# A change to a kernel

A Trainium2 kernel in raw Bass. Each change is traced through the code before it is run; then its result is given, and at the end why.

## The inputs

From the reference program:

~~~python
kernel_name = 'mk_lm_tower_d2_tok_ids512_r4_1322f5'
~~~

The reference program's inputs, by name, type and shape:

~~~text
x: int32 [64, 128]
L0_tok_token_table: float32 [15, 128]
L0_tok_pos_table: float32 [1024, 128]
L0_tok_row_table: float32 [30, 64]
L0_tok_col_table: float32 [30, 64]
L0_tok_w_spatial: float32 [128, 128]
L0_tok_ln_gamma: float32 [128]
L0_tok_ln_beta: float32 [128]
L0_attn_Wq: float32 [128, 1024]
L0_attn_bq: float32 [1024]
L0_attn_Wk: float32 [128, 1024]
L0_attn_bk: float32 [1024]
L0_attn_Wv: float32 [128, 1024]
L0_attn_bv: float32 [1024]
L0_attn_Wp: float32 [1024, 128]
L0_attn_bp: float32 [128]
L0_ffn_router_w: float32 [11, 128]
L0_ffn_W1: float32 [6, 128, 341]
L0_ffn_b1: float32 [6, 341]
L0_ffn_W2: float32 [6, 341, 128]
L0_ffn_b2: float32 [6, 128]
L1_attn_input_proj: float32 [128, 1024]
L1_attn_output_proj: float32 [1024, 128]
L1_attn_a_log: float32 [16]
L1_attn_b_proj: float32 [1024, 16]
L1_attn_c_proj: float32 [1024, 16]
L1_attn_dt_proj: float32 [1024]
L1_attn_skip_proj: float32 [1024]
L1_attn_amplitudes_real: float32 [2]
L1_attn_amplitudes_imag: float32 [2]
L1_attn_rotation_angles: float32 [2, 2]
L1_attn_walk_hamiltonian: float32 [2, 2]
L1_ffn_ln1_g: float32 [128]
L1_ffn_ln1_b: float32 [128]
L1_ffn_ln2_g: float32 [128]
L1_ffn_ln2_b: float32 [128]
L1_ffn_wq: float32 [128, 128]
L1_ffn_bq: float32 [128]
L1_ffn_wk: float32 [128, 128]
L1_ffn_bk: float32 [128]
L1_ffn_wv: float32 [128, 128]
L1_ffn_bv: float32 [128]
L1_ffn_wo: float32 [128, 128]
L1_ffn_bo: float32 [128]
L1_ffn_router_w: float32 [128, 8]
L1_ffn_router_b: float32 [8]
L1_ffn_w1: float32 [8, 128, 512]
L1_ffn_b1: float32 [8, 512]
L1_ffn_w2: float32 [8, 512, 128]
L1_ffn_b2: float32 [8, 128]
~~~

## The kernel

This version passes the check below. Parts that the changes do not touch are left out, as marked.

~~~python
import math
from contextlib import ExitStack
import numpy as np
import concourse.bass as bass
from concourse import mybir
F32 = mybir.dt.float32
I32 = mybir.dt.int32
ALU = mybir.AluOpType
ACT = mybir.ActivationFunctionType
X = mybir.AxisListType.X
P = 128
LN_EPS = 1e-5
# ... lines 13 to 15 left out
HEADS = 8
# ... lines 17 to 19 left out
CHUNKS = -(-FFN_ROWS // P)
# ... lines 21 to 24 left out
DK = P // HEADS
MOE_E, MOE_F = 8, 512
MOE_C = MOE_F // P
TABLE_ROWS = 96
SCALE = 1.0 / math.sqrt(P)
# ... lines 30 to 38 left out
def constants(nb):
# ... lines 40 to 71 left out
    rows = np.zeros((P, CHUNKS * P))
# ... lines 73 to 84 left out
    where, at = {}, 0
# ... lines 86 to 89 left out
def wait(eng, sem, n, own=False):
    if isinstance(n, int):
        if n > 0:
            eng.wait_ge(sem, n)
        return
    value = eng.to_reg(n)
    if own:
        eng.wait_ge(sem, 1)
    eng.wait_ge(sem, value)
def at(start, n=1):
    return bass.ds(start, n)
def build(nc, io, out, nb, where):
# ... lines 102 to 106 left out
    sorted_x = nc.dram_tensor("sorted_x", (sorted_rows, P + 1), F32).ap()
    with ExitStack() as ctx:
        def sb(name, shape, dt=F32):
            return ctx.enter_context(nc.sbuf_tensor(name, shape, dt))
        def sem(name):
            return ctx.enter_context(nc.semaphore(name))
        bank = [ctx.enter_context(nc.psum_tensor(f"bank{k}", [P, 512], F32)) for k in range(8)]
        A, B, C, D, E = bank[0:2], bank[2:4], bank[4:6], bank[6], bank[7]
        con = sb("con", [P, n_const])
        def const(name, rows=P):
            a, w = where[name]
            return con[0:rows, a:a + w]
        ident = const("ident")
        H = sb("H", [P, nb, P])
        wide = sb("wide", [P, nb * (P + 1)])
        H2 = wide[:, 0:nb * P].rearrange("p (b d) -> p b d", d=P)
        named = wide[:].rearrange("p (b d) -> p b d", d=P + 1)
        neg_half = sb("neg_half", [P, 1])
        w1 = sb("w1", [P, MOE_E, MOE_F])
        w2 = sb("w2", [P, MOE_E, MOE_C, P])
        vec = sb("vec", [P, P])
        vecT = sb("vecT", [P, P])
# ... lines 129 to 143 stand in the diff
            taken[0] += n
            assert taken[0] <= 420
            return small[:, taken[0] - n:taken[0]]
        arena = sb("arena", [P, 12544])
        used = [0]
        def room(*shape):
            n = int(np.prod(shape))
            a = arena[:, used[0]:used[0] + n]
            used[0] += n
            assert used[0] <= 12544, used[0]
            if len(shape) == 2:
                return a.rearrange("p (a b) -> p a b", a=shape[0])
            if len(shape) == 3:
                return a.rearrange("p (a b c) -> p a b c", a=shape[0], b=shape[1])
            return a
# ... lines 159 to 168 left out
        mx, negm, rsum, rinv = piece(HEADS), piece(HEADS), piece(HEADS), piece(HEADS)
        st1, mv1, ve1, rs1 = piece(6), piece(2), piece(1), piece(1)
        st2, mv2, ve2, rs2, nb2 = piece(6), piece(2), piece(1), piece(1), piece(1)
        st3, mv3, ve3 = piece(6), piece(2), piece(1)
# ... lines 173 to 183 left out
        con_in, ids_in, proj_in, table_in, rows_in = (
            sem("con_in"), sem("ids_in"), sem("proj_in"), sem("table_in"), sem("rows_in"))
        wp_in, moe_in, ffn_in = sem("wp_in"), sem("moe_in"), sem("ffn_in")
        ids_out = sem("ids_out")
        zeroed, ids_ready, ids_placed = sem("zeroed"), sem("ids_ready"), sem("ids_placed")
        a_prep_pe, a_prep_dve, a_prep_act = sem("a_prep_pe"), sem("a_prep_dve"), sem("a_prep_act")
        bc_done, oh_ready, em_done, em_evac = (
            sem("bc_done"), sem("oh_ready"), sem("em_done"), sem("em_evac"))
        mv1_ready, rs1_ready, t1_ready, h_ready = (
            sem("mv1_ready"), sem("rs1_ready"), sem("t1_ready"), sem("h_ready"))
        mv2_ready, rs2_ready, xs_ready = sem("mv2_ready"), sem("rs2_ready"), sem("xs_ready")
        g_done, g_evac = sem("g_done"), sem("g_evac")
        xw_done, xw_evac = sem("xw_done"), sem("xw_evac")
        gw_done, gw_evac = sem("gw_done"), sem("gw_evac")
        u_done, u_evac = sem("u_done"), sem("u_evac")
        s_done, negmax, exp_done, p_ready = (
            sem("s_done"), sem("negmax"), sem("exp_done"), sem("p_ready"))
        pt_done, pt_evac = sem("pt_done"), sem("pt_evac")
        o_done, o_added, bp_added, mv3_ready, rs3_ready = (
            sem("o_done"), sem("o_added"), sem("bp_added"), sem("mv3_ready"), sem("rs3_ready"))
        vec_zero, vec_in, late_in = sem("vec_zero"), sem("vec_in"), sem("late_in")
        spin_ready, waves_ready = sem("spin_ready"), sem("waves_ready")
        xn_ready, tb_done, xt_evac = sem("xn_ready"), sem("tb_done"), sem("xt_evac")
        rt_pe, rt_dve, rt_act = sem("rt_pe"), sem("rt_dve"), sem("rt_act")
        up_done, gelu_done, hw_ready, down_done = (
            sem("up_done"), sem("gelu_done"), sem("hw_ready"), sem("down_done"))
        ot_ready, ott_done, ffn_added, mvs_ready, rs4_ready = (
            sem("ot_ready"), sem("ott_done"), sem("ffn_added"), sem("mvs_ready"), sem("rs4_ready"))
# ... lines 212 to 220 stand in the diff
        e_dve, e_pe, e_act = sem("e_dve"), sem("e_pe"), sem("e_act")
        empty_ready, emptied, scattered = sem("empty_ready"), sem("emptied"), sem("scattered")
        f_in = [sem(f"f_in{k}") for k in range(4)]
        f_out = [sem(f"f_out{k}") for k in range(4)]
        f_t, f_xt, f_w, f_u, f_g, f_d, f_y = (sem(f"f_{n}") for n in ("t", "xt", "w", "u", "g", "d", "y"))
        phase_done = [sem(f"phase_{c}_done") for c in "ABCDE"]
        stored = sem("stored")
        def half(t, h):
            return t.rearrange("p h d -> p (h d)")[:, 512 * h:512 * h + 512]
        def heads4(b, n=P):
            return b[:, 0:4 * n].rearrange("p (h d) -> p h d", h=4)
        def on(b):
            return not isinstance(b, int) or 0 <= b < nb
        def upto(n, most=nb):
            return min(n, most) if isinstance(n, int) else n
# ... lines 236 to 276 left out
        aq, ak, av, ao = room(P), room(P), room(P), room(P)
        router_w, router_b = room(MOE_E), room(MOE_E)
        used[0] = 0
        logits = room(nb, MOE_E)
        km, pts2 = room(HEADS, P), room(HEADS, P)
# ... lines 282 to 292 stand in the diff
        probs, count, cmp = room(nb, MOE_E), room(nb, MOE_E), room(nb, MOE_E)
        chosen, kept, final = room(nb, MOE_E), room(nb, MOE_E), room(nb, MOE_E)
        total, running, rank = room(nb, MOE_E), room(nb, MOE_E), room(nb, MOE_E)
        best, slot, total_p, dropped = room(nb), room(nb), room(nb), room(nb)
        slot_i = room(nb).bitcast(I32)
        by_tile = room(tiles, MOE_E)
        tile_e = room(tiles)
        table_i = room(tiles).bitcast(I32)
        filled, ends, starts, base = piece(8), piece(8), piece(8), piece(8)
        tile_x, tile_y = room(4, P + 1), room(4, P)
        tile_token = room(4).bitcast(I32)
# ... lines 304 to 309 left out
        def run_groups(eng, body, last, peeled=2):
# ... lines 311 to 336 left out
        def ontile(t):
            return not isinstance(t, int) or 0 <= t < tiles
        @block.sync
        def _(sp):
            sp.dma_start(grid[0].bitcast(I32)[:, 0:P], io["x"]).then_inc(ids_in, 16)
            sp.dma_start(con[:], io["constants"]).then_inc(con_in, 16)
            for k, n in enumerate("qkv"):
                sp.dma_start(raw[k].rearrange("p h d -> p (h d)"), io[f"L0_attn_W{n}"]).then_inc(proj_in, 16)
                sp.dma_start(raw_bias[k:k + 1, :], io[f"L0_attn_b{n}"].unsqueeze(0)).then_inc(proj_in, 16)
            for dst, n in ((amp[:, 0:2], "amplitudes_real"), (amp[:, 2:4], "amplitudes_imag"), (a_log, "a_log")):
                sp.dma_start(dst, io["L1_attn_" + n].partition_broadcast(P)).then_inc(late_in, 16)
            for dst, n in ((rot, "rotation_angles"), (walk, "walk_hamiltonian")):
                sp.dma_start(dst, io["L1_attn_" + n].rearrange("a b -> (a b)").partition_broadcast(P)).then_inc(late_in, 16)
            sp.wait_ge(zeroed, 2)
            sp.dma_start(table[0:VOCAB, :], io["L0_tok_token_table"]).then_inc(table_in, 16)
# ... lines 352 to 359 stand in the diff
            for r, a in ((0, io["L1_attn_dt_proj"].rearrange("(c p) -> c p", p=P)),
                         (8, io["L1_attn_skip_proj"].rearrange("(c p) -> c p", p=P)),
# ... lines 362 to 368 stand in the diff
            for k in range(3):
                sp.dma_start(ids_rows[k], grid[k][:, 0:P]).then_inc(ids_out, 16)
            sp.wait_ge(ids_out, 48)
            sp.dma_start(idrow[0:3, :, :], ids_rows).then_inc(ids_placed, 16)
            sp.dma_start(f1[:, 0:FFN_ROWS].rearrange("p (e f) -> p e f", e=FFN_E),
                         io["L0_ffn_W1"].rearrange("e d f -> d e f")).then_inc(ffn_in, 16)
            w2_rows = io["L0_ffn_W2"].rearrange("e f d -> (e f) d")
            sp.dma_start(f2[:, 0:15, :], w2_rows[0:15 * P, :].rearrange("(c p) d -> p c d", p=P)).then_inc(ffn_in, 16)
            sp.dma_start(f2[0:FFN_ROWS - 15 * P, 15, :], w2_rows[15 * P:FFN_ROWS, :]).then_inc(ffn_in, 16)
            sp.dma_start(fb2[:], io["L0_ffn_b2"]).then_inc(ffn_in, 16)
            sp.dma_start(w1[:], io["L1_ffn_w1"].rearrange("e d f -> d e f")).then_inc(moe_in, 16)
            sp.dma_start(w2[:], io["L1_ffn_w2"].rearrange("e (c f) d -> f e c d", c=MOE_C)).then_inc(moe_in, 16)
            sp.dma_start(b2[:], io["L1_ffn_b2"].rearrange("e d -> (e d)").partition_broadcast(P)
                         .rearrange("p (e d) -> p e d", e=MOE_E)).then_inc(moe_in, 16)
            sp.wait_ge(phase_done[0], 4)
            sp.dma_start(ip_raw, io["L1_attn_input_proj"].rearrange("d (c p) -> d c p", p=P)).then_inc(late_in, 16)
            sp.dma_start(op_raw, io["L1_attn_output_proj"].rearrange("(c p) d -> p c d", p=P)).then_inc(late_in, 16)
            sp.dma_start(bproj, io["L1_attn_b_proj"].rearrange("(c p) n -> p c n", p=P)).then_inc(late_in, 16)
            sp.dma_start(cproj, io["L1_attn_c_proj"].rearrange("(c p) n -> p c n", p=P)).then_inc(late_in, 16)
            sp.wait_ge(empty_ready, 1)
            sp.dma_start(sorted_x.rearrange("(p c) d -> p c d", p=P),
                         empty.unsqueeze(1).broadcast_to([P, tiles, P + 1])).then_inc(emptied, 16)
            sp.wait_ge(phase_done[1], 4)
            for dst, n in ((aq, "wq"), (ak, "wk"), (av, "wv"), (ao, "wo"), (router_w, "router_w")):
                sp.dma_start(dst, io["L1_ffn_" + n]).then_inc(dw_in, 16)
            sp.dma_start(router_b, io["L1_ffn_router_b"].partition_broadcast(P)).then_inc(dw_in, 16)
            with sp.Fori(0, groups) as g:
                sp.wait_ge(d_hadd, 4 * g + 4)
                sp.dma_start(out[at(4 * g, 4), :, :].rearrange("b t d -> t b d"),
                             H[:, at(4 * g, 4), :]).then_inc(stored, 16)
# ... lines 399 to 414 stand in the diff
            pool.drain().then_inc(empty_ready, 1)
            pool.memset(f1[:, FFN_ROWS:CHUNKS * P], 0.0)
            pool.memset(f2[:, 15, :], 0.0)
# ... lines 418 to 424 stand in the diff
                return pool.tensor_tensor(out, ve, neg_half[:], ALU.pow)
            def step(j, par):
                if on(j + 3):
                    wait(pool, t1_ready, j + 4)
                    pool.tensor_tensor(t2, t1, gamma, ALU.mult)
                    pool.drain()
                    pool.tensor_tensor(H[:, at(j + 3), :], t2.unsqueeze(1), beta.unsqueeze(1), ALU.add).then_inc(h_ready, 1)
# ... lines 432 to 435 left out
                if on(j + 2):
                    wait(pool, xs_ready, j + 2, own=True)
# ... lines 438 to 443 left out
                if on(j + 4):
                    wait(pool, mv1_ready, j + 5, own=True)
                    rsqrt(rs1, ve1, mv1).then_inc(rs1_ready, 1)
                if on(j - 2):
                    wait(pool, mv3_ready, j - 1, own=True)
# ... lines 449 to 452 left out
                    pool.tensor_tensor(mrstd[:, at(j - 2)], mv3[:, 0:1], rstd[:, at(j - 2)], ALU.mult).then_inc(rs3_ready, 1)
# ... lines 454 to 456 left out
            def group(g, par):
                if ongroup(g - 1):
                    wait(pool, mvs_ready, g, own=True)
                    pool.tensor_scalar(ve4, mv4[:, :, 1], LN_EPS, None, ALU.add)
                    pool.drain()
                    pool.tensor_tensor(rstd[:, at(4 * g - 4, 4)], ve4, neg_half[:].broadcast_to([P, 4]), ALU.pow)
# ... lines 463 to 465 left out
            run_groups(pool, group, groups + 1)
            finish(pool, 1)
            enter(pool, 2)
            finish(pool, 2)
            enter(pool, 3)
# ... lines 471 to 515 stand in the diff
            pool.wait_ge(emptied, 16)
            for b in range(nb):
                pool.indirect_dma_start(sorted_x, bass.IndirectOffsetOnAxis(ap=slot_i[:, b:b + 1], axis=0), named[:, b, :],
                                        None, bounds_check=sorted_rows - 1, oob_is_err=False).then_inc(scattered, 16)
            finish(pool, 4)
            pool.wait_ge(stored, 16 * groups)
            def tile(i, k):
                t = 4 * i + k
                if ontile(t - 1):
                    n = (k - 1) % 4
                    wait(pool, f_y, t, own=True)
                    pool.indirect_dma_start(out.rearrange("b t d -> (b t) d"),
                                            bass.IndirectOffsetOnAxis(ap=tile_token[:, n:n + 1], axis=0), tile_y[:, n, :], None,
                                            bounds_check=tokens - 1, oob_is_err=False,
                                            compute_op=ALU.add).then_inc(f_out[n], 16)
            run_tiles(pool, tile)
            for n in range(4):
                pool.wait_ge(f_out[n], 16 * len(range(n, tiles, 4)))
# ... lines 534 to 678 left out
        def router0(dve):
            lg, pr, sel = pl[0:nb, 0:11], pl[0:nb, 11:22], pl[0:nb, 22:33]
# ... lines 681 to 762 left out
        def _(dve):
# ... lines 764 to 803 left out
            for h in range(2):
                last = dve.tensor_copy(wq[:, :, 64 * h:64 * h + 64].rearrange("p h e -> p e h"),
                                       A[h][:].rearrange("p (e h) -> p e h", h=HEADS))
            dve.wait_ge(a_prep_pe, 4)
            dve.tensor_copy(vecT[:], D[:, 256:384])
            dve.tensor_copy(gs, D[:, 0:P])
            dve.tensor_copy(t2[:, 0:TABLE_ROWS], D[:, P:P + TABLE_ROWS])
            dve.drain().then_inc(a_prep_dve, 1)
            dve.wait_ge(a_prep_pe, 5)
            dve.wait_ge(table_in, 64)
# ... lines 814 to 820 stand in the diff
                return dve.bn_aggr(mv, st)
            def step(j, par):
                if on(j):
                    for h in range(2):
                        m = slice(4 * h, 4 * h + 4)
                        wait(dve, s_done, 2 * j + h + 1)
                        dve.tensor_reduce(mx[:, m], heads4(C[h]), X, ALU.max)
                        dve.drain()
                        wait(dve, exp_done, 2 * j + h - 1)
                        dve.tensor_scalar(negm[:, m], mx[:, m], -SCALE, None, ALU.mult).then_inc(negmax, 1)
                if on(j + 5):
                    wait(dve, bc_done, j + 6)
                    wait(dve, em_done, j + 4)
                    dve.tensor_scalar(onehot[0:TABLE_ROWS, (par + 1) % 2, :], D[0:TABLE_ROWS, P:2 * P],
                                      const("key", TABLE_ROWS), None, ALU.is_equal).then_inc(oh_ready, 1)
                if on(j + 3):
                    wait(dve, rs1_ready, j + 4)
                    wait(dve, h_ready, j + 3)
                    dve.tensor_scalar(t1, t0, mv1[:, 0:1], rs1, ALU.subtract, ALU.mult).then_inc(t1_ready, 1)
# ... lines 840 to 843 left out
                if on(j + 1):
                    wait(dve, g_done, j + 2)
                    wait(dve, gw_done, 2 * j + 2)
                    dve.tensor_copy(gs, D[:, 0:P]).then_inc(g_evac, 1)
                if on(j + 2):
                    wait(dve, rs2_ready, j + 2, own=True)
                    wait(dve, h_ready, j + 3)
                    stats(st2, mv2, H[:, at(j + 2), :]).then_inc(mv2_ready, 1)
# ... lines 852 to 902 left out
            def group(g, par):
                for c in range(CHUNKS):
# ... lines 905 to 911 left out
                    if c == 8 and ongroup(g - 1):
                        wait(dve, ott_done, g)
                        rows = group_rows(H, g - 1)
# ... lines 915 to 923 left out
                if ongroup(g):
                    wait(dve, ott_done, g)
                    wait(dve, down_done, 16 * g + 16)
                    dve.tensor_tensor(ot, D[:].rearrange("p (b d) -> p b d", b=4),
                                      b2w[:, at(4 * g, 4)].unsqueeze(2).broadcast_to([P, 4, P]), ALU.add).then_inc(ot_ready, 1)
# ... lines 929 to 932 left out
            def states(g, par):
                if ongroup(g):
                    normalize(g, par, cxn, ct_done).then_inc(cxn_ready, 1)
                if ongroup(g - 1):
                    wait(dve, cz_done, g)
                    z = (B, C)[(par + 1) % 2]
                    for k in range(2):
                        rows = H[:, at(4 * g - 4 + 2 * k, 2), :]
# ... lines 941 to 948 left out
            for h in range(2):
                dve.wait_ge(c_pe, 7 + h)
                dve.tensor_copy(hb[:, :, 8 * h:8 * h + 8].rearrange("p b n -> p n b"), B[h][:, 0:nh].rearrange("p (n b) -> p n b", b=nb))
            dve.drain().then_inc(c_dve, 1)
            for q in range(nb // 8):
                for h in range(2):
                    dve.wait_ge(c_pe, 10 + 2 * q + h)
                    rows = H[:, 8 * q + 4 * h:8 * q + 4 * h + 4, :]
                    dve.tensor_tensor(rows, rows, (A, B)[q % 2][h][:].rearrange("p (b d) -> p b d", b=4), ALU.add).then_inc(c_added, 1)
# ... lines 958 to 1010 stand in the diff
                    dve.reciprocal(rctx.unsqueeze(2), c4[:, :, DK:DK + 1])
                    dve.drain()
                    wait(dve, d_t3, j + 3)
                    dve.tensor_tensor(ctxs.rearrange("p (h n) -> p h n", h=HEADS), c4[:, :, 0:DK],
                                      rctx.unsqueeze(2).broadcast_to([P, HEADS, DK]), ALU.mult).then_inc(d_ctx, 1)
            run_steps(dve, attend, **D_STEPS)
            finish(dve, 3)
            enter(dve, 4)
            routing(dve)
            finish(dve, 4)
            def tile(i, k):
                t = 4 * i + k
                if ontile(t + 1):
                    n = (k + 1) % 2
                    e = dve.value_load(table_i[0:1, at(t + 1)], min_val=0, max_val=MOE_E - 1)
# ... lines 1026 to 1038 stand in the diff
            run_tiles(dve, tile)
        @block.scalar
        def _(act):
            act.wait_ge(spin_ready, 1)
            act.activation(waves, spin, ACT.Sin).then_inc(waves_ready, 1)
            for k, (w, src) in enumerate(((wk, B), (wv, C))):
# ... lines 1045 to 1050 left out
            def step(j, par):
                if on(j - 1):
                    wait(act, o_done, j - 1)
                    for h in range(2):
                        wait(act, pt_done, 2 * j + h - 1)
                        act.activation(half(pts, h), B[h][:], ACT.Copy).then_inc(pt_evac, 1)
                if on(j):
                    wait(act, p_ready, 2 * j)
                    for h in range(2):
                        wait(act, negmax, 2 * j + h + 1)
                        for k in range(4):
                            c = 4 * h + k
                            last = act.activation(prob[:, c, :], C[h][:, k * P:k * P + P], ACT.Exp, bias=negm[:, c:c + 1],
                                                  scale=SCALE, accum_out=rsum[:, c:c + 1])
                        last.then_inc(exp_done, 1)
                if on(j + 1):
                    wait(act, s_done, 2 * j + 2)
                    for h in range(2):
                        wait(act, gw_done, 2 * j + h + 3)
                        act.activation(half(gws, h), B[h][:], ACT.Copy).then_inc(gw_evac, 1)
# ... lines 1071 to 1080 left out
            def group(g, par):
                for c in range(CHUNKS):
# ... lines 1083 to 1085 left out
                    act.activation(hid[:, c % 4].rearrange("p b d -> p (b d)"), ring[c % 4][:], ACT.Gelu,
                                   bias=fb1[:, c:c + 1]).then_inc(gelu_done, 1)
# ... lines 1088 to 1103 left out
            def states(g, par):
                if ongroup(g):
                    wait(act, cz_done, g - 1)
                    wait(act, ct_done, g + 1)
                    act.activation(cxt[:, par].rearrange("p b d -> p (b d)"), A[par][:], ACT.Copy).then_inc(cxt_evac, 1)
                if ongroup(g - 1):
                    wait(act, c_added, g, own=True)
# ... lines 1111 to 1123 left out
            act.preload_act_table(ACT.Exp)
            def attend(j, par):
                def exponentials(h):
                    wait(act, d_neg, 2 * j + h + 1)
                    for k in range(4):
                        c = 4 * h + k
# ... lines 1130 to 1149 stand in the diff
                    wait(act, d_wl, j - 3)
                    parts = [k for k, o in enumerate((2, -3, -6)) if on(j + o)]
                    a, b = min(parts), max(parts) + 1
                    if b - a != len(parts):
                        for k in parts:
                            act.activation(turned[:, k, :], A[0][:, k * P:k * P + P], ACT.Copy)
                    else:
                        act.activation(turned[:, a:b, :].rearrange("p a b -> p (a b)"), A[0][:, a * P:b * P], ACT.Copy)
# ... lines 1158 to 1173 stand in the diff
                if ontile(t + 1):
                    wait(act, f_u, t)
                    wait(act, f_t, t + 2)
                    act.activation(tile_xT[:, (k + 1) % 2, :], A[(k + 1) % 2][:, 0:P], ACT.Copy).then_inc(f_xt, 1)
                if ontile(t):
                    wait(act, f_d, t - 1)
                    wait(act, f_u, t + 1)
                    for c in range(MOE_C):
                        last = act.activation(tile_h[:, k % 2, c, :], B[k % 2][:, c * P:c * P + P], ACT.Gelu,
                                              bias=tile_b1[:, k % 2, c:c + 1])
# ... lines 1184 to 1186 left out
        def _(pe):
            pe.wait_ge(con_in, 16)
            pe.wait_ge(proj_in, 96)
            for r, dst in enumerate((A, B, C)):
                for h in range(2):
                    pe.matmul(dst[h][:], const("centre"), half(raw[r], h), start=True, stop=False)
                    last = pe.matmul(dst[h][:], const("bias_pick", 3)[:, r * P:(r + 1) * P], raw_bias[0:3, 512 * h:512 * h + 512],
                                     start=False, stop=True)
# ... lines 1195 to 1201 stand in the diff
            pe.matmul(E[0:TABLE_ROWS, 0:P], t2[:, 0:TABLE_ROWS], gs, start=True, stop=True).then_inc(a_prep_pe, 1)
            pe.wait_ge(a_prep_dve, 2)
            pe.wait_ge(a_prep_act, 1)
            pe.wait_ge(wp_in, 16)
            pe.wait_ge(ids_placed, 16)
            def step(j, par):
# ... lines 1208 to 1215 left out
                if on(j + 5):
                    wait(pe, oh_ready, j + 5)
                    wait(pe, g_evac, upto(j + 1))
                    pe.matmul(D[0:TABLE_ROWS, P:2 * P], const("spread", 3), idrow[0:3, at(j + 5), :],
                              start=True, stop=True).then_inc(bc_done, 1)
                if on(j - 1):
                    wait(pe, em_evac, upto(j + 4))
# ... lines 1223 to 1228 left out
                if on(j + 1):
                    wait(pe, oh_ready, upto(j + 6))
                    wait(pe, xs_ready, j + 2)
                    pe.matmul(D[:, 0:P], xs, xs, start=True, stop=True).then_inc(g_done, 1)
                    for h in range(2):
                        wait(pe, u_evac, 2 * j + h + 1)
                        pe.matmul(A[h][:], xs, half(wp, h), start=True, stop=True).then_inc(xw_done, 1)
# ... lines 1236 to 1353 left out
            for q in range(nb // 8):
                for h in range(2):
                    if q >= 2:
                        pe.wait_ge(c_added, groups + 2 * (q - 2) + h + 1)
                    pe.matmul((A, B)[q % 2][h][:], hT[:, q, :], back8.rearrange("p b d -> p (b d)")[:, 512 * h:512 * h + 512],
                              start=True, stop=True).then_inc(c_pe, 1)
            finish(pe, 2)
# ... lines 1361 to 1382 stand in the diff
                    wait(pe, d_lg, j - 7)
                    if on(j - 4):
                        pe.matmul(E[:, 0:P], ident, ctx_bias, start=True, stop=False)
                        last = pe.matmul(E[:, 0:P], turned[:, 1, :], ao, start=False, stop=True)
                    if on(j - 7):
                        last = pe.matmul(E[:, P:P + MOE_E], turned[:, 2, :], router_w, start=True, stop=True)
# ... lines 1389 to 1395 stand in the diff
                    last.then_inc(d_t3, 1)
                if on(j - 2):
                    wait(pe, d_ctx, j - 2)
                    wait(pe, d_pts, 2 * j - 2)
                    for h in range(HEADS):
                        last = pe.matmul(D[:, h * (DK + 1):(h + 1) * (DK + 1)], pts2[:, h, :], vals[:, (par - 2) % 4, h, :],
                                         start=True, stop=True)
                    last.then_inc(d_pv, 1)
                if on(j - 1):
                    for h in range(2):
                        wait(pe, d_pts, 2 * j + h - 3)
                        wait(pe, d_exp, 2 * j + h - 1)
                        for k in range(4):
                            last = pe.transpose(B[h][:, k * P:k * P + P], prob2[:, (par + 1) % 2, 4 * h + k, :], ident)
                        last.then_inc(d_pt, 1)
# ... lines 1411 to 1414 left out
            for src, banks, ready in ((chosen, A, 2), (final, B, 3)):
                pe.wait_ge(e_dve, ready)
                flat = src.rearrange("p b e -> p (b e)")
                pe.matmul(banks[0][:, 0:n8], const("before"), flat, start=True, stop=True)
                pe.matmul(banks[1][:, 0:n8], const("ones"), flat, start=True, stop=True).then_inc(e_pe, 1)
            pe.wait_ge(moe_in, 48)
            enter(pe, 5)
            def tile(i, k):
                t = 4 * i + k
                if ontile(t + 1):
                    n = (k + 1) % 4
                    wait(pe, f_xt, t)
                    wait(pe, f_in[n], 16 * (i + (k + 1) // 4) + 16)
                    pe.transpose(A[n % 2][:, 0:P], tile_x[:, n, 0:P], ident).then_inc(f_t, 1)
# ... lines 1429 to 1455 left out
def kernel(**inputs):
    import concourse.bacc as bacc
    from concourse.bass_utils import run_bass_kernel_spmd
    nb = inputs["x"].shape[0]
    blob, where = constants(nb)
    nc = bacc.Bacc("TRN2", target_bir_lowering=False, num_devices=1)
    arrays, io = {}, {}
    for name in INPUTS + ["constants"]:
        a = blob if name == "constants" else np.ascontiguousarray(inputs[name])
        arrays[f"in_{name}"] = a
        io[name] = nc.dram_tensor(f"in_{name}", a.shape, mybir.dt.from_np(a.dtype), kind="ExternalInput").ap()
# ... lines 1467 to 1470 left out
~~~

## The check

Each version is built for the chip and then run in the instruction-level simulator with its race detector on. The run must end, and the outputs must be finite and agree with the reference within bounds. A version can fail by a data race, a semaphore race, a deadlock, NaN or inf, wrong values, a read of memory that it has not written, or a refusal by the build. The simulator fills memory that was never written with NaN and refuses most reads of bytes that still belong to an earlier tile. The race detector takes semaphore waits and drains, with what follows from them, as order. Queue order serves between TensorE's matmuls and transposes, except in the row-tile case below; on another engine it does not order a compute instruction's write after an earlier compute instruction's read, whatever the distance. It also counts as data races, when nothing orders them, two engines on one PSUM bank and 32-partition quadrant, reads included; two matmuls from different row tiles of one tiling mode into one bank and quadrant; and two Pool instructions in which different Q7 cores both read or both write the same 16 partitions, the cores being counted from each operand's start partition. A wait on an engine's compute instruction covers its earlier compute instructions. Most reads of SBUF or PSUM bytes last written under another tensor's name are refused, padding included.

## Change 1, to the kernel above

~~~diff
--- before.py
+++ after.py
@@ -129,15 +129,16 @@
         empty = sb("empty", [P, P + 1])[:]
         dt_col, skip_col = vecT[:, 0:8], vecT[:, 8:16]
         b1, fb1 = vecT[:, 16:48], vecT[:, 48:64]
-        part_w, bq_col, bk_col, bv_col = vecT[:, 64:75], vecT[:, 75:76], vecT[:, 76:77], vecT[:, 77:78]
+        part_w, qkv_b = vecT[:, 64:75], vecT[:, 75:78]
+        bq_col, bk_col, bv_col = vecT[:, 75:76], vecT[:, 76:77], vecT[:, 77:78]
+        g1_col, be1_col, g2_col, be2_col = (vecT[:, k:k + 1] for k in range(78, 82))
         b2 = sb("b2", [P, MOE_E, P])
         f1 = sb("f1", [P, CHUNKS * P])
         f2 = sb("f2", [P, CHUNKS, P])
         fb2 = sb("fb2", [FFN_E, P])
-        rowsP = sb("rowsP", [P, 11, P])
-        gamma, beta, bp, g1, be1, g2, be2, bo, ctx_bias = (rowsP[:, k, :] for k in range(9))
-        pos = rowsP[:, 9, :]
-        table = rowsP[0:TABLE_ROWS, 10, :]
+        rowsP = sb("rowsP", [P, 7, P])
+        gamma, beta, bp, bo, ctx_bias, pos = (rowsP[:, k, :] for k in range(6))
+        table = rowsP[0:TABLE_ROWS, 6, :]
         small = sb("small", [P, 420])
         taken = [0]
         def piece(n):
@@ -212,9 +213,9 @@
         cxn_ready, ct_done, cxt_evac, cz_done, cz_evac, c_added = (
             sem("cxn_ready"), sem("ct_done"), sem("cxt_evac"), sem("cz_done"), sem("cz_evac"), sem("c_added"))
         c_pe, c_dve, c_act = sem("c_pe"), sem("c_dve"), sem("c_act")
-        (d_mv1, d_rs1, d_n2, d_r, d_qkv, d_qv, d_km, d_pv, d_ctx, d_x2, d_lg, d_mv3, d_rs3, d_hadd, d_n3, d_h2,
-         d_h2c) = (sem(f"d_{n}") for n in ("mv1", "rs1", "n2", "r", "qkv", "qv", "km", "pv", "ctx", "x2", "lg",
-                                           "mv3", "rs3", "hadd", "n3", "h2", "h2c"))
+        (d_mv1, d_rs1, d_n2, d_qkv, d_qv, d_km0, d_km1, d_pv, d_ctx, d_x2, d_lg, d_mv3, d_rs3, d_hadd, d_n3) = (
+            sem(f"d_{n}") for n in ("mv1", "rs1", "n2", "qkv", "qv", "km0", "km1", "pv", "ctx", "x2", "lg", "mv3",
+                                    "rs3", "hadd", "n3"))
         d_s, d_neg, d_exp, d_pt, d_pts = (sem(f"d_{n}") for n in ("s", "neg", "exp", "pt", "pts"))
         d_t3, d_ts, d_wl = sem("d_t3"), sem("d_ts"), sem("d_wl")
         dw_in, d_prep_pe, d_prep_dve = sem("dw_in"), sem("d_prep_pe"), sem("d_prep_dve")
@@ -282,11 +283,10 @@
         prob2 = room(2, HEADS, P)
         vals = room(4, HEADS, DK + 1)
         turned = room(3, P)
-        qT, n2, r1, att_in, x2, n3, r2, h2, ctxs = (room(P) for _ in range(9))
-        bv_all = room(P)
+        qT, n2, x2 = room(2, P), room(2, P), room(2, P)
+        kT, n3, ctxs, bv_all, be2_all = (room(P) for _ in range(5))
         assert used[0] <= low_end + STATES * P
-        mva, mvc, rsa, rsb, mra, mrb, va, vb = (
-            piece(2), piece(2), piece(1), piece(1), piece(1), piece(1), piece(1), piece(1))
+        mva, mvc, va2, rs2x, mr2x = piece(2), piece(2), piece(2), piece(2), piece(2)
         rsc, mrc, vc, rctx = piece(1), piece(1), piece(1), piece(HEADS)
         sta, stc = piece(6), piece(6)
         used[0] = 512
@@ -352,8 +352,7 @@
             sp.dma_start(t1[32:32 + MAX_H, 0:64], io["L0_tok_row_table"]).then_inc(table_in, 16)
             sp.dma_start(t1[64:64 + MAX_W, 64:128], io["L0_tok_col_table"]).then_inc(table_in, 16)
             sp.dma_start(t0, io["L0_tok_w_spatial"]).then_inc(table_in, 16)
-            for k, n in enumerate(["L0_tok_ln_gamma", "L0_tok_ln_beta", "L0_attn_bp", "L1_ffn_ln1_g", "L1_ffn_ln1_b",
-                                   "L1_ffn_ln2_g", "L1_ffn_ln2_b", "L1_ffn_bo"]):
+            for k, n in enumerate(["L0_tok_ln_gamma", "L0_tok_ln_beta", "L0_attn_bp", "L1_ffn_bo"]):
                 sp.dma_start(rowsP[:, k, :], io[n].partition_broadcast(P)).then_inc(rows_in, 16)
             sp.dma_start(pos, io["L0_tok_pos_table"][0:P, :]).then_inc(rows_in, 16)
             sp.dma_start(wp, io["L0_attn_Wp"].rearrange("(h n) d -> n h d", h=HEADS)).then_inc(wp_in, 16)
@@ -362,7 +361,9 @@
                          (16, io["L1_ffn_b1"].rearrange("e (c p) -> (e c) p", p=P)),
                          (48, ffn_b1[0:15 * P].rearrange("(c p) -> c p", p=P)),
                          (64, io["L0_ffn_router_w"]), (75, io["L1_ffn_bq"].unsqueeze(0)),
-                         (76, io["L1_ffn_bk"].unsqueeze(0)), (77, io["L1_ffn_bv"].unsqueeze(0))):
+                         (76, io["L1_ffn_bk"].unsqueeze(0)), (77, io["L1_ffn_bv"].unsqueeze(0)),
+                         (78, io["L1_ffn_ln1_g"].unsqueeze(0)), (79, io["L1_ffn_ln1_b"].unsqueeze(0)),
+                         (80, io["L1_ffn_ln2_g"].unsqueeze(0)), (81, io["L1_ffn_ln2_b"].unsqueeze(0))):
                 sp.dma_start(vec[r:r + a.shape[0], :], a).then_inc(vec_in, 16)
             sp.dma_start(vec[63:64, 0:FFN_ROWS - 15 * P], ffn_b1[15 * P:FFN_ROWS].unsqueeze(0)).then_inc(vec_in, 16)
             sp.wait_ge(ids_ready, 1)
@@ -399,16 +400,17 @@
             sp.wait_ge(scattered, 16 * nb)
             def tile(i, k):
                 t = 4 * i + k
-                if ontile(t + 2):
-                    wait(sp, f_y, t - 1, own=True)
-                    n = (k + 2) % 4
-                    sp.dma_start(tile_x[:, n, :], sorted_x[at((t + 2) * P, P), :]).then_inc(f_in[n], 16)
+                if ontile(t + 3):
+                    wait(sp, f_t, t, own=True)
+                    wait(sp, f_w, t)
+                    n = (k + 3) % 4
+                    sp.dma_start(tile_x[:, n, :], sorted_x[at((t + 3) * P, P), :]).then_inc(f_in[n], 16)
             run_tiles(sp, tile)
             sp.wait_ge(stored, 16 * groups)
         @block.gpsimd
         def _(pool):
             pool.memset(t1, 0.0)
-            pool.memset(rowsP[0:P, 10, :], 0.0)
+            pool.memset(rowsP[:, 6, :], 0.0)
             pool.memset(vec[:], 0.0)
             pool.memset(empty[:, 0:P], 0.0)
             pool.memset(empty[:, P:P + 1].bitcast(I32), tokens)
@@ -418,7 +420,7 @@
             pool.drain().then_inc(zeroed, 2)
             pool.memset(neg_half[:], -0.5)
             pool.drain()
-            pool.wait_ge(rows_in, 9 * 16)
+            pool.wait_ge(rows_in, 5 * 16)
             def rsqrt(out, ve, mv):
                 pool.tensor_scalar(ve, mv[:, 1:2], LN_EPS, None, ALU.add)
                 pool.drain()
@@ -471,45 +473,31 @@
             pool.memset(vals[:, :, :, DK:DK + 1], 1.0)
             pool.drain()
             def attend(j, par):
-                if on(j + 3):
-                    wait(pool, d_n2, j + 4)
-                    pool.tensor_tensor(r1, n2, g1, ALU.mult)
-                    pool.drain()
-                    wait(pool, d_t3, j + 3)
-                    pool.tensor_tensor(att_in, r1, be1, ALU.add).then_inc(d_r, 1)
                 if on(j + 4):
                     wait(pool, d_n2, j + 4, own=True)
                     wait(pool, d_mv1, j + 5, own=True)
-                    rsqrt(rsa, va, mva)
+                    pool.tensor_scalar(va2[:, 0:1], mva[:, 1:2], LN_EPS, None, ALU.add)
+                    pool.tensor_scalar(va2[:, 1:2], mva[:, 1:2], 1 + LN_EPS, LN_EPS ** 2, ALU.mult, ALU.add)
                     pool.drain()
-                    pool.tensor_tensor(vb, rsa, rsa, ALU.mult)
-                    pool.tensor_tensor(mra, mva[:, 0:1], rsa, ALU.mult)
+                    pool.tensor_tensor(rs2x, va2, neg_half[:].broadcast_to([P, 2]), ALU.pow)
                     pool.drain()
-                    pool.tensor_tensor(vb, vb, mva[:, 1:2], ALU.mult)
-                    pool.drain()
-                    pool.tensor_scalar(vb, vb, LN_EPS, None, ALU.add)
-                    pool.drain()
-                    pool.tensor_tensor(rsb, vb, neg_half[:], ALU.pow)
-                    pool.drain()
-                    pool.tensor_tensor(mrb, mra, rsb, ALU.mult)
-                    pool.tensor_tensor(rsb, rsa, rsb, ALU.mult)
+                    pool.tensor_scalar(mr2x, rs2x, mva[:, 0:1], None, ALU.mult)
                     pool.drain().then_inc(d_rs1, 1)
-                if on(j - 5):
-                    wait(pool, d_n3, j - 4)
-                    pool.tensor_tensor(r2, n3, g2, ALU.mult)
-                    pool.drain()
-                    wait(pool, d_t3, upto(j + 3, nb + 8))
-                    wait(pool, d_h2c, j - 5)
-                    pool.tensor_tensor(h2, r2, be2, ALU.add).then_inc(d_h2, 1)
+                if on(j + 1):
+                    wait(pool, d_s, 2 * j + 2)
+                    wait(pool, d_qv, j + 2)
+                    pool.tensor_tensor(km[:, 4:8, :], kT.unsqueeze(1).broadcast_to([P, 4, P]),
+                                       const("head_of_row")[:, 4:8].unsqueeze(2).broadcast_to([P, 4, P]),
+                                       ALU.mult).then_inc(d_km1, 1)
                 if on(j - 4):
                     wait(pool, d_x2, j - 3)
                     rows = H[:, at(j - 4), :]
-                    pool.tensor_tensor(rows, rows, x2.unsqueeze(1), ALU.add).then_inc(d_hadd, 1)
+                    pool.tensor_tensor(rows, rows, x2[:, par % 2].unsqueeze(1), ALU.add).then_inc(d_hadd, 1)
                     wait(pool, d_n3, j - 4, own=True)
                     wait(pool, d_mv3, j - 3)
                     rsqrt(rsc, vc, mvc)
                     pool.drain()
-                    pool.tensor_tensor(mrc, mvc[:, 0:1], rsc, ALU.mult).then_inc(d_rs3, 1)
+                    pool.tensor_scalar(mrc, rsc, mvc[:, 0:1], -1.0, ALU.mult, ALU.mult).then_inc(d_rs3, 1)
             run_steps(pool, attend, **D_STEPS)
             finish(pool, 3)
             pool.wait_ge(e_dve, 4)
@@ -814,7 +802,7 @@
             dve.tensor_tensor(table, table, E[0:TABLE_ROWS, 0:P], ALU.add)
             dve.drain().then_inc(a_prep_dve, 1)
             dve.wait_ge(con_in, 16)
-            dve.wait_ge(rows_in, 9 * 16)
+            dve.wait_ge(rows_in, 5 * 16)
             def stats(st, mv, src):
                 dve.bn_stats(st, src)
                 dve.drain()
@@ -958,53 +946,62 @@
             finish(dve, 2)
             enter(dve, 3)
             dve.tensor_copy(named[:, :, P].bitcast(I32), const("token_number"))
+            dve.tensor_copy(be2_all, be2_col.broadcast_to([P, P]))
+            dve.drain().then_inc(d_prep_dve, 1)
+            dve.wait_ge(d_prep_pe, 1)
+            dve.tensor_tensor(qkv_b, qkv_b, D[:, 0:3], ALU.add)
+            dve.tensor_tensor(router_b, router_b, D[:, 8:16], ALU.add)
+            dve.tensor_tensor(b1, b1, D[:, 16:48], ALU.add)
+            for w, scale in ((aq, g1_col), (ak, g1_col), (av, g1_col), (router_w, g2_col)):
+                dve.tensor_scalar(w, w, scale, None, ALU.mult)
+            dve.drain()
             dve.tensor_copy(bv_all, bv_col.broadcast_to([P, P]))
             dve.drain().then_inc(d_prep_dve, 1)
-            dve.wait_ge(d_prep_pe, 1)
-            dve.tensor_tensor(ctx_bias, D[:, 0:P], bo, ALU.add)
-            dve.wait_ge(dw_in, 6 * 16)
+            dve.wait_ge(d_prep_pe, 2)
+            dve.tensor_tensor(ctx_bias, D[:, 64:64 + P], bo, ALU.add)
             dve.drain().then_inc(d_prep_dve, 1)
             def attend(j, par):
-                if on(j):
-                    for h in range(2):
-                        m = slice(4 * h, 4 * h + 4)
-                        wait(dve, d_s, 2 * j + h + 1)
-                        dve.tensor_reduce(mx[:, m], heads4(C[h]), X, ALU.max)
-                        dve.drain()
-                        wait(dve, d_exp, 2 * j + h - 1)
-                        dve.tensor_scalar(negm[:, m], mx[:, m], -DK ** -0.5, None, ALU.mult).then_inc(d_neg, 1)
+                def largest(h):
+                    m = slice(4 * h, 4 * h + 4)
+                    wait(dve, d_s, 2 * j + h + 1)
+                    dve.tensor_reduce(mx[:, m], heads4(C[h]), X, ALU.max)
+                    dve.drain()
+                    wait(dve, d_exp, 2 * j + h - 1)
+                    dve.tensor_scalar(negm[:, m], mx[:, m], -DK ** -0.5, None, ALU.mult).then_inc(d_neg, 1)
                 if on(j + 3):
                     wait(dve, d_rs1, j + 4)
-                    wait(dve, d_r, j + 3)
-                    dve.tensor_scalar(named[:, at(j + 3), 0:P], H[:, at(j + 3), :], rsa, mra, ALU.mult, ALU.subtract)
-                    dve.tensor_scalar(n2.unsqueeze(1), H[:, at(j + 3), :], rsb, mrb, ALU.mult, ALU.subtract)
+                    wait(dve, d_t3, j + 2)
+                    dve.tensor_scalar(n2[:, (par + 1) % 2].unsqueeze(1), H[:, at(j + 3), :], rs2x[:, 1:2], mr2x[:, 1:2],
+                                      ALU.mult, ALU.subtract)
+                    dve.tensor_scalar(named[:, at(j + 3), 0:P], H[:, at(j + 3), :], rs2x[:, 0:1], mr2x[:, 0:1],
+                                      ALU.mult, ALU.subtract)
                     dve.drain().then_inc(d_n2, 1)
                 if on(j + 4):
                     wait(dve, d_rs1, j + 4, own=True)
                     stats(sta, mva, H[:, at(j + 4), :]).then_inc(d_mv1, 1)
+                if on(j):
+                    largest(0)
                 if on(j + 1):
-                    wait(dve, d_s, 2 * j + 2)
-                    wait(dve, d_qkv, j + 2)
+                    wait(dve, d_s, 2 * j + 1)
                     wait(dve, d_qv, j + 2)
-                    dve.scalar_tensor_tensor(km, A[1][:, P:2 * P].unsqueeze(1).broadcast_to([P, HEADS, P]), bk_col,
-                                             const("head_of_row").unsqueeze(2).broadcast_to([P, HEADS, P]),
-                                             ALU.add, ALU.mult).then_inc(d_km, 1)
-                if on(j - 5):
-                    wait(dve, d_rs3, j - 4)
-                    wait(dve, d_h2, j - 5)
-                    dve.tensor_scalar(n3, x2, rsc, mrc, ALU.mult, ALU.subtract).then_inc(d_n3, 1)
+                    dve.tensor_tensor(km[:, 0:4, :], kT.unsqueeze(1).broadcast_to([P, 4, P]),
+                                      const("head_of_row")[:, 0:4].unsqueeze(2).broadcast_to([P, 4, P]),
+                                      ALU.mult).then_inc(d_km0, 1)
+                if on(j):
+                    largest(1)
                 if on(j - 7):
                     wait(dve, d_wl, j - 3)
                     dve.tensor_tensor(logits[:, at(j - 7), :], E[:, P:P + MOE_E].unsqueeze(1), router_b.unsqueeze(1),
                                       ALU.add).then_inc(d_lg, 1)
                 if on(j - 4):
                     wait(dve, d_wl, j - 3)
-                    wait(dve, d_n3, j - 4)
-                    wait(dve, d_hadd, j - 4)
-                    dve.tensor_tensor(x2.unsqueeze(1), E[:, 0:P].unsqueeze(1), named[:, at(j - 4), 0:P], ALU.add).then_inc(d_x2, 1)
+                    wait(dve, d_n3, j - 5)
+                    wait(dve, d_hadd, j - 5)
+                    dve.tensor_tensor(x2[:, par % 2].unsqueeze(1), E[:, 0:P].unsqueeze(1), named[:, at(j - 4), 0:P],
+                                      ALU.add).then_inc(d_x2, 1)
                     dve.drain()
                     wait(dve, d_rs3, j - 4, own=True)
-                    stats(stc, mvc, x2).then_inc(d_mv3, 1)
+                    stats(stc, mvc, x2[:, par % 2]).then_inc(d_mv3, 1)
                 if on(j - 2):
                     wait(dve, d_pv, j - 1)
                     c4 = D[:, 0:HEADS * (DK + 1)].rearrange("p (h n) -> p h n", h=HEADS)
@@ -1026,13 +1023,16 @@
                     wait(dve, f_g, t)
                     dve.tensor_copy(tile_w1[:, n, :].unsqueeze(1), w1[:, at(e), :])
                     dve.tensor_copy(tile_b1[:, n, :], b1[:, at(e * MOE_C, MOE_C)])
+                    m = (k + 1) % 4
+                    wait(dve, f_out[m], 16 * (i + (k + 1) // 4))
+                    wait(dve, f_in[m], 16 * (i + (k + 1) // 4) + 16)
+                    dve.tensor_copy(tile_token[:, m:m + 1], tile_x[:, m, P:P + 1].bitcast(I32))
                     dve.drain().then_inc(f_w, 1)
                 if ontile(t - 1):
                     e = dve.value_load(table_i[0:1, at(t - 1)], min_val=0, max_val=MOE_E - 1)
                     n = (k - 1) % 4
                     wait(dve, f_out[n], 16 * (i + (k - 1) // 4))
                     wait(dve, f_d, t)
-                    dve.tensor_copy(tile_token[:, n:n + 1], tile_x[:, n, P:P + 1].bitcast(I32))
                     dve.tensor_tensor(tile_y[:, n, :].unsqueeze(1), C[(k - 1) % 2][:, 0:P].unsqueeze(1), b2[:, at(e), :],
                                       ALU.add)
                     dve.drain().then_inc(f_y, 1)
@@ -1130,20 +1130,31 @@
                         last = act.activation(prob2[:, par % 2, c, :], C[h][:, k * P:k * P + P], ACT.Exp, bias=negm[:, c:c + 1],
                                               scale=DK ** -0.5)
                     last.then_inc(d_exp, 1)
-                if on(j - 6):
-                    wait(act, d_h2, j - 5, own=True)
-                    act.activation(named[:, at(j - 6), 0:P], h2.unsqueeze(1), ACT.Copy).then_inc(d_h2c, 1)
+                if on(j - 2):
+                    wait(act, d_pv, j - 2)
+                    for h in range(2):
+                        wait(act, d_pt, 2 * j + h - 3)
+                        act.activation(half(pts2, h), B[h][:], ACT.Copy).then_inc(d_pts, 1)
+                if on(j + 1):
+                    wait(act, d_s, 2 * j)
+                    wait(act, d_km0, j + 1)
+                    wait(act, d_km1, j + 1)
+                    wait(act, d_pv, j - 2)
+                    wait(act, d_qkv, j + 2)
+                    act.activation(kT, A[1][:, P:2 * P], ACT.Identity, bias=bk_col)
+                    act.activation(qT[:, (par + 1) % 2], A[1][:, 0:P], ACT.Identity, bias=bq_col)
+                    act.activation(vals[:, (par + 1) % 4, :, 0:DK], A[1][:, 2 * P:3 * P].rearrange("p (h n) -> p h n", h=HEADS),
+                                   ACT.Copy)
+                    act.drain().then_inc(d_qv, 1)
+                if on(j - 5):
+                    wait(act, d_t3, upto(j + 2, nb + 8), own=True)
+                    wait(act, d_rs3, j - 4, own=True)
+                    act.activation(n3, x2[:, (par - 1) % 2], ACT.Identity, bias=mrc, scale=rsc)
+                    act.activation(named[:, at(j - 5), 0:P], x2[:, (par - 1) % 2].unsqueeze(1), ACT.Identity, bias=mrc, scale=rsc)
+                    act.drain().then_inc(d_n3, 1)
                 if on(j):
                     wait(act, d_pt, 2 * j - 2)
                     exponentials(0)
-                if on(j + 1):
-                    wait(act, d_qkv, j + 2)
-                    wait(act, d_s, 2 * j + 2)
-                    wait(act, d_pv, j - 2)
-                    act.activation(qT, A[1][:, 0:P], ACT.Identity, bias=bq_col)
-                    act.activation(vals[:, (par + 1) % 4, :, 0:DK], A[1][:, 2 * P:3 * P].rearrange("p (h n) -> p h n", h=HEADS),
-                                   ACT.Copy)
-                    act.drain().then_inc(d_qv, 1)
                 if on(j + 2) or on(j - 3) or on(j - 6):
                     wait(act, d_t3, j + 3)
                     wait(act, d_qkv, upto(j + 2))
@@ -1158,16 +1169,13 @@
                     act.drain().then_inc(d_ts, 1)
                 if on(j):
                     exponentials(1)
-                if on(j - 1):
-                    wait(act, d_pv, j - 2)
-                    for h in range(2):
-                        wait(act, d_pt, 2 * j + h - 1)
-                        act.activation(half(pts2, h), B[h][:], ACT.Copy).then_inc(d_pts, 1)
             run_steps(act, attend, **D_STEPS)
             finish(act, 3)
             act.wait_ge(e_dve, 1)
             act.activation(probs, logits, ACT.Exp).then_inc(e_act, 1)
             act.preload_act_table(ACT.Gelu)
+            for e in range(MOE_E):
+                act.activation(w1[:, e, :], w1[:, e, :], ACT.Copy, scale=g2_col)
             finish(act, 4)
             def tile(i, k):
                 t = 4 * i + k
@@ -1195,7 +1203,7 @@
                 last.then_inc(a_prep_pe, 1)
             pe.wait_ge(table_in, 64)
             pe.transpose(D[:, 0:P], t0, ident)
-            pe.wait_ge(vec_in, 9 * 16)
+            pe.wait_ge(vec_in, 13 * 16)
             pe.transpose(D[:, 256:384], vec[:], ident)
             pe.transpose(D[:, P:P + TABLE_ROWS], t1[0:TABLE_ROWS, :], ident[0:TABLE_ROWS, 0:TABLE_ROWS]).then_inc(a_prep_pe, 1)
             pe.wait_ge(a_prep_dve, 1)
@@ -1361,22 +1369,31 @@
             enter(pe, 3)
             pe.wait_ge(dw_in, 6 * 16)
             pe.wait_ge(d_prep_dve, 1)
-            pe.matmul(D[:, 0:P], bv_all, ao, start=True, stop=True).then_inc(d_prep_pe, 1)
+            for k, w in enumerate((aq, ak, av)):
+                pe.matmul(D[:, k:k + 1], w, be1_col, start=True, stop=True)
+            pe.matmul(D[:, 8:8 + MOE_E], be2_all, router_w, start=True, stop=True)
+            pe.wait_ge(moe_in, 48)
+            for e in range(MOE_E):
+                for c in range(MOE_C):
+                    k = 16 + e * MOE_C + c
+                    last = pe.matmul(D[:, k:k + 1], w1[:, e, c * P:c * P + P], be2_col, start=True, stop=True)
+            last.then_inc(d_prep_pe, 1)
             pe.wait_ge(d_prep_dve, 2)
+            pe.matmul(D[:, 64:64 + P], bv_all, ao, start=True, stop=True).then_inc(d_prep_pe, 1)
+            pe.wait_ge(d_prep_dve, 3)
             def attend(j, par):
-                if on(j):
-                    wait(pe, d_qv, j + 1)
-                    wait(pe, d_km, j + 1)
-                    for h in range(2):
-                        wait(pe, d_exp, 2 * j + h - 1)
-                        pe.matmul(C[h][:], qT, half(km, h), start=True, stop=True).then_inc(d_s, 1)
                 if on(j + 1):
                     wait(pe, d_qv, j + 1)
-                    wait(pe, d_km, j + 1)
                     wait(pe, d_ts, j + 2)
                     pe.matmul(A[1][:, 0:P], aq, turned[:, 0, :], start=True, stop=True)
                     pe.matmul(A[1][:, P:2 * P], ak, turned[:, 0, :], start=True, stop=True)
                     pe.matmul(A[1][:, 2 * P:3 * P], turned[:, 0, :], av, start=True, stop=True).then_inc(d_qkv, 1)
+                if on(j):
+                    wait(pe, d_qv, j + 1)
+                    for h, ready in enumerate((d_km0, d_km1)):
+                        wait(pe, ready, j + 1)
+                        wait(pe, d_exp, 2 * j + h - 1)
+                        pe.matmul(C[h][:], qT[:, par % 2], half(km, h), start=True, stop=True).then_inc(d_s, 1)
                 if on(j - 4) or on(j - 7):
                     wait(pe, d_ts, j + 2)
                     wait(pe, d_x2, upto(j - 4))
@@ -1389,7 +1406,7 @@
                     last.then_inc(d_wl, 1)
                 if on(j + 2) or on(j - 3) or on(j - 6):
                     wait(pe, d_ts, j + 2)
-                    for k, (o, src, ready) in enumerate(((2, att_in, d_r), (-3, ctxs, d_ctx), (-6, h2, d_h2))):
+                    for k, (o, src, ready) in enumerate(((2, n2[:, par % 2], d_n2), (-3, ctxs, d_ctx), (-6, n3, d_n3))):
                         if on(j + o):
                             wait(pe, ready, j + o + 1)
                             last = pe.transpose(A[0][:, k * P:k * P + P], src, ident)
~~~

### Trace

1. Inventory, in diff order.
 - vecT gains `qkv_b` (75:78) and g1, be1, g2, be2 columns 78..81. rowsP shrinks to 7 rows, table at row 6.
 - Semaphores: d_r, d_km, d_h2, d_h2c go; d_km0, d_km1 come.
 - Arena: qT, n2, x2 doubled; kT, n3, ctxs, bv_all, be2_all single. Small pieces va2, rs2x, mr2x.
 - Sync: `rows_in` and `vec_in` DMA lists; the tile_x prefetch goes from t+2 to t+3.
 - Pool: both LayerNorm scales in one pow; half of km; mrc negated.
 - DVE: folding of be1, be2, g1, g2; reordered attend; the tile_token copy moves to tile t+1.
 - ACT: kT, n3 and named writes, pts2 moved, w1 scaled in place.
 - PE: prep matmuls in D, qkv before the scores, n2/n3 as transpose sources.

2. Input counts. rowsP loads are gamma, beta, bp, bo (k 0..3) plus pos: 5 DMAs, matching `5 * 16`. The tuple gives bo=3, ctx_bias=4, pos=5, table=6, which agrees. The vec list has 12 entries plus the extra row 63, so 13, matching `13 * 16`. Rows 78..81 of vec transpose into vecT columns 78..81.

3. Space. The small pieces were 4+6=10 floats and are now 5×2=10. The P-wide rooms go from 10 to 11, since qT, n2, x2 take 6 and the others 5. The assert uses `low_end` and `STATES`, whose lines are left out; no verdict rests on it. Semaphores drop by two.

4. Algebra. Two successive normalizations give 1/sqrt((v+e)(v/(v+e)+e)) = 1/sqrt(v(1+e)+e²), which is what `1 + LN_EPS, LN_EPS ** 2` computes. mr2x = rs·mean, used with subtract. mrc = -mean·rs, used as an additive bias. Both signs are right.

5. Prep. PE waits `dw_in` 96 and `d_prep_dve` 1, then writes D columns 0..2 and 8..15, then waits `moe_in` 48 and writes 16..47, each with start=True and stop=True. The Trainium skill says first_mm clears bits, not data, so finished columns survive. `w1.T @ be2` lands at 16+4e+c, the order of b1. DVE waits `d_prep_pe` 1 before reading D and before scaling aq, ak, av, router_w, so be1 and be2 meet unscaled weights. A drain precedes the bv_all copy, PE waits 2, and ctx_bias follows `d_prep_pe` 2. Closed.

6. ACT scales w1 with `scale=g2_col` after `e_dve` 1. The PE reads of w1 precede d_prep_pe, DVE's later work and that wait. The tile copies of w1 follow phase 4.

7. Counting attend. `d_t3` and `d_ts` begin at j=-2 and reach j+3 after step j. `d_wl` begins at j=4 and reaches j-3. `d_qkv` reaches j+2, `d_s` 2j+2, `d_pv` j-1.

8. Does kT survive until km is built? ACT writes item j+1 after `d_km0, j + 1` and `d_km1, j + 1`, both counts of item j. qT slot (j+1)%2 held item j-1, whose scores give d_s=2j, the value waited for. vals slot (j+1)%4 held item j-3, released by `d_pv, j - 2`. All three hold.

9. n2 slots. DVE at step j writes item j+3 in slot (par+1)%2, last used by item j+1. PE transposed that at step j-1, giving d_t3=j+2. The wait is `d_t3, j + 2`, which suffices because there are two slots.

10. x2 slots. Item j-4 overwrites item j-6 after `d_n3, j - 5` and `d_hadd, j - 5`, the counts of item j-6. ACT reads slot (par-1)%2 for item j-5, the slot it was written to one step earlier. rsc and mrc are rewritten only after `d_n3, j - 4`. Closed.

11. n3 has one slot. Does ACT overwrite it too early? At step j ACT runs `wait(act, d_t3, upto(j + 2, nb + 8), own=True)` and then writes n3 for item j-5. The previous content is item j-6. PE transposes that through `(-6, n3, d_n3)` in its own step j, after `wait(pe, ready, j + o + 1)`, that is d_n3≥j-5. Only the end of that step gives d_t3=j+3.
 Numbers: at j=5 ACT writes item 0, harmless. At j=6 ACT writes item 1 once d_t3≥8. PE step 5 supplies that 8, and step 5 has no n3 transpose because on(-1) is false. PE step 6 reads item 0 and raises d_t3 to 9. At j=10 ACT needs 12 while the read of item 4 ends at 13. At j=nb+4 the wait is nb+6 while the read of item nb-2 ends at nb+7.

12. Does another wait cover it? Before this write in step j, ACT has d_pv≥j-2 and d_pt≥2j-2 (PE step j-1), d_s≥2j (step j-1), and d_qkv≥j+2, which is PE step j but its first matmul group, before the transposes. `d_rs3, j - 4` comes from Pool step j-1, which follows DVE's d_mv3 of item j-5, which follows d_wl≥j-4, from PE step j-1. d_km0 and d_km1 are from step j-1. The step-j wait `d_t3, j + 3` stands after the n3 write, before the turned copies. The d_n3 wait on PE orders only the write of item j-6 before the read. Nothing orders the read of item j-6 before the write of item j-5.

13. Is it a deadlock instead? PE step j needs d_ts≥j+2, d_n2≥j+3, d_ctx≥j-2, d_km1≥j+1 and d_exp≥2j, all from the other engines' steps j-1; its pv needs d_pts 2j-2 from the top of ACT step j. ACT's later d_neg waits follow scores that PE can issue. DVE's km0 needs d_qv j+2, from ACT at step j after PE's first group. No cycle is visible.

14. PSUM banks. PE rewrites B[h] for item j-1 after d_pts 2j+h-3, the count of item j-2. A[1] is guarded by d_qv, C[h] by d_exp, and A[0] by d_ts.

15. Tiles. Sync loads tile t+3 into the slot of t-1, whose transpose gives f_t=t and whose token copy gives f_w=t; both are waited for. The tile_token copy waits for f_out of the earlier round and for f_in. This part holds.

16. Forecast: prep, scales and tile prefetch appear sound. The n3 overwrite on ACT against PE's transpose of the preceding item is unordered from j=6 onward, on every later trip. The detector should report an SBUF data race there, whatever values result.

Verdict before the run: it fails with a data race (chance of passing: 4 in 100).

### Result

The version failed with a data race.

~~~text
RaceCondition: Single-core race (core 0)
WRITE(arena) without proper synchronization with prior op READ(arena) which is PE instruction #3534, but this WRITE is only synchronized with PE instructions through #3527.
Prior Instruction I-8681 :  PE Matmult wait:S[d_n3]>=1 out=[dt.float32@bank0_set+256:[[512, 128], [1, 128]]] in=[dt.float32@con_set:[[3839, 128], [1, 128]], dt.float32@arena_set+6432:[[12544, 128], [1, 128]]] start_tensor_calc=True stop_tensor_calc=True is_transpose=True tile_size=(128, 128) tile_position=(0, 0)  update:S[d_t3]++1
Current Instruction I-6177 : ACT Activation wait:S[d_rs3]>=2 out=[dt.float32@arena_set+6432:[[12544, 128], [1, 128]]] in=[dt.float32@arena_set+6176:[[12544, 128], [1, 128]], dt.float32@small_set+228:[[420, 128], [1, 1]], dt.float32@small_set+227:[[420, 128], [1, 1]], 0] func=ActivationFunctionType.Identity 
~~~

## Trying a fix

Step 11's fault: arena+6432 is n3; ACT's write at `d_rs3` 2 is item 1, PE's read at `d_n3` 1 item 0, j=6. ACT needs `d_t3` j+3. Step 6 misses another unordered overwrite: ACT scales w1 after `e_act`, while DVE's first tile copy has no later ACT wait.

~~~diff
--- before.py
+++ after.py
@@ -1148,5 +1148,5 @@
                     act.drain().then_inc(d_qv, 1)
                 if on(j - 5):
-                    wait(act, d_t3, upto(j + 2, nb + 8), own=True)
+                    wait(act, d_t3, upto(j + 3, nb + 8), own=True)
                     wait(act, d_rs3, j - 4, own=True)
                     act.activation(n3, x2[:, (par - 1) % 2], ACT.Identity, bias=mrc, scale=rsc)
@@ -1173,8 +1173,8 @@
             finish(act, 3)
             act.wait_ge(e_dve, 1)
+            for e in range(MOE_E):
+                act.activation(w1[:, e, :], w1[:, e, :], ACT.Copy, scale=g2_col)
             act.activation(probs, logits, ACT.Exp).then_inc(e_act, 1)
             act.preload_act_table(ACT.Gelu)
-            for e in range(MOE_E):
-                act.activation(w1[:, e, :], w1[:, e, :], ACT.Copy, scale=g2_col)
             finish(act, 4)
             def tile(i, k):
~~~

PE's transposes of step j need only the other engines' steps j-1, so waiting for `d_t3` j+3 closes no cycle; its largest value, nb+7, is below the total nb+8. With w1 scaled before the exponential, `e_act` covers it, and routing likely waits for that before using probs. The PE reads of w1 still precede `e_dve` 1. The left-out starting index of run_tiles, now needed for t=-3, is the main remaining risk. Chance of passing: 83 in 100.

The patched version passed the check.

The run confirms that n3's new wait cures the race without deadlock, and that `run_tiles` reaches t=-3; the patched version was not run on a chip. It gives up ACT's overlap of n3 with PE's transposes of that step. No run tested the w1 hunk apart from the n3 hunk, so its race is not proven: it rests on left-out routing and `run_tiles`. It also puts probs behind the scaling.

## Why change 1 failed

The rule comes from the checker: a compute instruction's write must follow another engine's earlier read of the same bytes through waits or drains. Before the change Pool wrote h2, the transpose's source, after `upto(j + 3, nb + 8)`; n3 had no PE reader, and no printed line scaled w1. The Trainium skill's architecture page calls unsynchronized access to the same memory a real hazard, so a chip could transpose the next item's data (not run).

The trace in hindsight. The forecast was right about the race on n3; step 16's words that the scales appear sound rest, as to w1, on step 6. Step 11 decided it and step 12 excluded other covers.

Step 6 is unsupported where it says "The tile copies of w1 follow phase 4." The printed DVE code goes from `finish(dve, 4)` straight to `tile`, with no enter after it. At t=-1 `wait(dve, f_g, t)` waits for nothing before the `tile_w1` copy. In the printed lines the exponential's `e_act` increment comes before ACT scales w1. A second race on w1 is therefore likely, though no run showed it (finish, routing and `run_tiles` are left out). The patched version scales w1 before that exponential, so a DVE wait on `e_act` covers the scaling too.

Step 3 left the arena bound open on left-out lines; both runs got past the build, so it holds.

To carry over. When a producer starts writing a buffer directly that another engine reads one item behind, check that its wait count includes the last read of the slot that it overwrites; with two slots that read lies one step earlier, but it still needs the wait. When a weight is scaled in place, find the wait, direct or through other engines, that puts the scaling before each other engine's later reads.
